# A change to a kernel

A Trainium2 kernel in raw Bass. Each change is traced through the code before it is run; then its result is given, and at the end why.

## The inputs

From the reference program:

~~~python
kernel_name = 'mk_gnn_preln_d4_gnn_r16_7fd9a1'
~~~

The reference program's inputs, by name, type and shape:

~~~text
x: float32 [6250, 256]
src: int32 [100000]
dst: int32 [100000]
edge_type_2: int32 [100000]
L0_gnn_W_in: float32 [256, 256]
L0_gnn_b_in: float32 [256]
L0_gnn_W_agg: float32 [3, 256, 256]
L0_gnn_W_self: float32 [3, 256, 256]
L0_gnn_b_hid: float32 [3, 256]
L0_gnn_W_out: float32 [256, 256]
L0_gnn_b_out: float32 [256]
L1_gnn_W: float32 [256, 256]
L1_gnn_att_src: float32 [8, 32]
L1_gnn_att_dst: float32 [8, 32]
L1_gnn_bias: float32 [256]
L1_gnn_gamma: float32 [256]
L1_gnn_beta: float32 [256]
L2_gnn_W0: float32 [256, 256]
L2_gnn_b0: float32 [256]
L2_gnn_g0: float32 [256]
L2_gnn_beta0: float32 [256]
L2_gnn_W1: float32 [256, 256]
L2_gnn_b1: float32 [256]
L2_gnn_g1: float32 [256]
L2_gnn_beta1: float32 [256]
L3_gnn_W_rel: float32 [2, 256, 256]
L3_gnn_b_rel: float32 [2, 256]
L3_gnn_W_ih: float32 [1024, 256]
L3_gnn_b_ih: float32 [1024]
L3_gnn_b_hh: float32 [1024]
L3_gnn_W1: float32 [128, 256]
L3_gnn_b1: float32 [128]
L3_gnn_W2: float32 [128, 128]
L3_gnn_b2: float32 [128]
L3_gnn_W3: float32 [256, 128]
L3_gnn_b3: float32 [256]
~~~

## The kernel

This version passes the check below. Parts that the changes do not touch are left out, as marked.

~~~python
from contextlib import ExitStack
import concourse.bass as bass
from concourse import mybir
F32 = mybir.dt.float32
I32 = mybir.dt.int32
I16 = mybir.dt.int16
BF16 = mybir.dt.bfloat16
ALU = mybir.AluOpType
ACT = mybir.ActivationFunctionType
AX = mybir.AxisListType.X
P = 128
LN_EPS = 1e-5
SLOPE = 0.2
def build(nc, io, out):
    N, D = io["x"].shape
    E = io["src"].shape[0]
    HEADS, DH = io["L1_gnn_att_src"].shape
    T = -(-N // P)
    NP = T * P
    C = -(-E // P)
    EP = C * P
    STEPS = C + T - 1
    U = 10
    HALF = U // 2
    TURNS = STEPS // U
    assert TURNS * U == STEPS
    SB = -(-(STEPS + HALF) // P)
# ... lines 28 to 30 left out
    GW = D + HEADS
# ... lines 32 to 34 left out
    H2 = D // 2
    Q = D // P
    ctx = ExitStack()
    with ctx:
        def sb(name, shape, dt=F32):
            return ctx.enter_context(nc.sbuf_tensor(name, shape, dt))
        sems = {}
        def sem(name):
            if name not in sems:
                sems[name] = ctx.enter_context(nc.semaphore(name))
            return sems[name]
        def dram(name, shape, dt=F32):
            return nc.dram_tensor(name, shape, dt).ap()
# ... lines 48 to 60 left out
        idx_rel = sb("idx_rel", [P, SB * P], I16)
# ... lines 62 to 64 left out
        READ, WRITE, ROWS, WROTE = HALF, HALF + 1, HALF + 2, HB + HALF
# ... lines 66 to 71 left out
        hbuf = sb("hbuf", [P, B, D])
        hT = sb("hT", [P, B * Q, P])
        tbuf = sb("tbuf", [P, B, GW])
        xb = sb("xb", [P, B, D])
        rb = sb("rb", [P, B, D])
        wbuf = sb("wbuf", [P, Q, 1152])
        gat_ring = [ring[:, 0:HALF, :], ring[:, HALF:U, :], tbuf[:, 0:HALF, :],
                    hbuf[:, :, :].rearrange("p j d -> p (j d)")[:, 0:HALF * GW].rearrange("p (u c) -> p u c", c=GW)]
        pbuf = sb("pbuf", [P, 1536])
        iota_row = sb("iota_row", [P, P])
        ident = sb("ident", [P, P])
# ... lines 83 to 111 left out
        at = [0]
# ... lines 113 to 144 left out
        come, done, tiles_read, tiles_same = (place(TURNS + T + 1)[0:1, :] for _ in range(4))
        zrows = xb[:, 0, :]
        before = hbuf[:, 0, 0:P]
        psum = ctx.enter_context(nc.psum_tensor("psum", [P, 8, 512], F32))
        psT = psum[:, 0:4, :].rearrange("p b (f c) -> p (b f) c", c=P)
        BANKS = 4
# ... lines 151 to 153 left out
        LOADS = {
            "in": ([("W_in", io["L0_gnn_W_in"]), ("agg", io["L0_gnn_W_agg"][0]), ("self", io["L0_gnn_W_self"][0])],
                   [("b_in", io["L0_gnn_b_in"]), ("b_hid", io["L0_gnn_b_hid"][0])]),
            "l0": ([("agg", io["L0_gnn_W_agg"][1]), ("self", io["L0_gnn_W_self"][1])], [("b_hid", io["L0_gnn_b_hid"][1])]),
            "l1": ([("agg", io["L0_gnn_W_agg"][2]), ("self", io["L0_gnn_W_self"][2])], [("b_hid", io["L0_gnn_b_hid"][2])]),
            "l2": ([("W_out", io["L0_gnn_W_out"]), ("W_gat", io["L1_gnn_W"])],
                   [("b_out", io["L0_gnn_b_out"]), ("att_src", io["L1_gnn_att_src"].rearrange("h d -> (h d)")),
                    ("att_dst", io["L1_gnn_att_dst"].rearrange("h d -> (h d)"))]),
            "ga": ([("W0", io["L2_gnn_W0"])],
                   [("bias", io["L1_gnn_bias"]), ("gamma", io["L1_gnn_gamma"]), ("beta", io["L1_gnn_beta"]), ("b_next", io["L2_gnn_b0"])]),
            "s0": ([("W1", io["L2_gnn_W1"])],
                   [("b_next", io["L2_gnn_b1"]), ("g", io["L2_gnn_g0"]), ("beta", io["L2_gnn_beta0"])]),
            "s1": ([("R0", io["L3_gnn_W_rel"][0]), ("R1", io["L3_gnn_W_rel"][1])],
# ... lines 167 to 173 stand in the diff
            at = 0
            for name, ap in ws:
                W[ph, name] = at
                at += ap.shape[1]
            at = 0
            for name, ap in rs:
                R[ph, name] = at
# ... lines 181 to 194 stand in the diff
            return pbuf[:, R[ph, name]:R[ph, name] + n]
        def over_batch(ap):
            return ap.unsqueeze(1).broadcast_to([P, B, ap.shape[1]])
        def heads(ap):
            return ap.rearrange("p (h d) -> p h d", h=HEADS)
        block = ctx.enter_context(nc.Block())
        PASSES = ["in", "l0", "l1", "l2", "ga", "s0", "s1"]
        SLOT_PHASES = ["l0", "l1", "s0", "fi"]
        STORES = [0 if ph in SLOT_PHASES else K for ph in PASSES[:-1]] + [2 * K]
        STORED = {ph: 1 + sum(STORES[:g]) for g, ph in enumerate(PASSES)}
# ... lines 205 to 207 left out
        TABLE_OF = [tables[n] for n in (0, 1, 0, 0, 0, 1, 0)]
# ... lines 209 to 216 left out
        def count(units, k, unit, items=1, j=None):
# ... lines 218 to 224 left out
        GAT = PASSES.index("l2")
# ... lines 226 to 241 left out
            with eng.Fori(0, GAT_TURNS) as i:
                run(i * 4 + FIRST, 4, FIRST)
            run(HALVES - FINAL, FINAL, HALVES - FINAL)
        TAIL = 3
# ... lines 246 to 252 stand in the diff
        def slot_count(units, ph, n, unit=None):
            names = units[ph] if units else [None]
            before = sum(len(units.get(p, [])) if units else 1 for p in SLOT_PHASES[:SLOT_PHASES.index(ph)]) * NS
            return n * len(names) + (before + names.index(unit) + 1)
        LAYERS = ["1", "2", "3"]
# ... lines 258 to 265 stand in the diff
            eng.load([reg], left_row[0:1, o, 4 * T - 1:4 * T])
            with eng.If(eng.snap(reg) < BY_TURNS):
                with eng.Fori(0, BY_TURNS) as m:
                    if regs:
                        eng.load(regs, left_row[0:1, o, bass.ds(m * 4 + first, len(regs))])
                    slot(m + TURNS, *([eng.snap(r, min_val=0, max_val=BY_TURNS if first else SPARE + n) for n, r in enumerate(regs)] if regs else [None, None]))
            with eng.Else():
                skip()
            for j in range(TAIL):
                slot(TURNS + BY_TURNS + j, BY_TURNS + j, BY_TURNS + j)
        def both(*fs):
            def f(*args):
                for g in fs:
                    g(*args)
# ... lines 280 to 285 left out
        def _(sp):
            def load_params(ph):
                ws, rs = LOADS[ph]
                done = sem(ph + "_params")
                for name, ap in ws:
                    n = ap.shape[1]
                    sp.dma_start(wbuf[:, :, W[ph, name]:W[ph, name] + n], ap.rearrange("(q p) n -> p q n", p=P)).then_inc(done, 16)
                for name, ap in rs:
                    n = ap.shape[0]
                    sp.dma_start(pbuf[:, R[ph, name]:R[ph, name] + n],
                                 ap.unsqueeze(0).broadcast_to([P, n])).then_inc(done, 16)
            def rows(ap, k, first=0):
                return tiled(ap)[:, bass.ds(k * B + first, B), :]
            sp.dma_start(res[0:N, :], io["x"]).then_inc(sem("x_copied"), 16)
            sp.wait_ge(sem("pads_set"), 1)
            for n, a in enumerate((io["src"], io["dst"], io["edge_type_2"])):
# ... lines 302 to 305 left out
                sp.dma_start(edges[whole:whole + 1, n, 0:E - whole * C], a[whole * C:E].unsqueeze(0)).then_inc(sem("edges"), 16)
# ... lines 307 to 311 left out
            def chunk_ends(o):
                sp.dma_start(last_rec, recs[o][:, P - 1:P].rearrange("c o -> o c"), allow_slow_non_contiguous=True).then_inc(sem("last_rec"), 16)
            def step_tiles(o):
# ... lines 315 to 318 left out
                sp.dma_start(tile_row, tile_row_dram[o].rearrange("s p -> (s p)").unsqueeze(0)).then_inc(sem("tile_row"), 16)
# ... lines 320 to 322 left out
            sp.dma_start(xb[:], rows(res, 0)).then_inc(sem("in_x"), 16)
            step_tiles(BY_DST)
            def first(k, more):
                if more:
                    sp.wait_ge(sem("in_h"), k * B + B)
                    sp.dma_start(xb[:], rows(res, k + 1)).then_inc(sem("in_x"), 16)
                sp.wait_ge(sem("taken_act"), count(TABLES, k, "in_tab", B))
                sp.dma_start(rows(tables[0], k), tbuf[:, :, 0:D]).then_inc(sem("stored"), 16)
            def settled(ph):
                if ph in SLOT_PHASES:
                    sp.wait_ge(sem("slot_taken"), 1 + slot_count(SLOT_P, ph, NS - 1, SLOT_P[ph][-1]))
# ... lines 334 to 338 left out
            def slots_out(ph):
                g, s = PASSES.index(ph) - 1, SLOT_PHASES.index(ph)
                def out(n, tile, stored, at):
                    sp.wait_ge(sem("slot_rows"), slot_count(None, ph, n))
                    sp.dma_start(tiled(TABLE_OF[g + 1])[:, bass.ds(tile, 1), :], tbuf[:, 0:1, 0:D]).then_inc(sem(stored), 16)
                    sp.wait_ge(sem(stored), at)
                    sp.sem_inc(sem("slot_out"), 1)
# ... lines 346 to 354 left out
                more_slots(sp, slot_regs[0], ORDER[g], slot, lambda: sp.sem_inc(sem("slot_out"), BY_TURNS), slot_regs)
# ... lines 356 to 364 left out
            def l2(k, more):
                sp.wait_ge(sem("l2_res"), k + 1)
                sp.dma_start(rows(res, k), rb[:]).then_inc(sem("l2_rstored"), 16)
                if more:
                    sp.wait_ge(sem("l2_rstored"), k * 16 + 16)
                    sp.dma_start(rb[:], rows(res, k + 1)).then_inc(sem("l2_r"), 16)
                sp.wait_ge(sem("taken_act"), count(TABLES, k, "l2_tab", B))
                sp.dma_start(rows(gat_table, k), tbuf[:]).then_inc(sem("stored"), 16)
            settled("l1")
            load_params("l2")
            sp.dma_start(rb[:], rows(res, 0)).then_inc(sem("l2_r"), 16)
            batches(sp, l2)
            def ga_own(k, more):
                if more:
                    sp.wait_ge(sem("ga_own"), k * 4 + 1)
                    sp.dma_start(tbuf[:], rows(gat_table, k + 1)).then_inc(sem("ga_xh"), 16)
            def ga(k, more):
                sp.wait_ge(sem("ga_x2"), k * B + B)
                sp.dma_start(rows(res, k), xb[:]).then_inc(sem("ga_rstored"), 16)
                if more:
                    sp.dma_start(rb[:], rows(res, k + 1)).then_inc(sem("ga_r"), 16)
                sp.wait_ge(sem("taken_act"), count(TABLES, k, "ga_tab", B))
                sp.dma_start(rows(tables[0], k), tbuf[:, :, 0:D]).then_inc(sem("stored"), 16)
# ... lines 388 to 391 left out
            sp.dma_start(tbuf[:], rows(gat_table, 0)).then_inc(sem("ga_xh"), 16)
            sp.dma_start(rb[:], rows(res, 0)).then_inc(sem("ga_r"), 16)
# ... lines 394 to 398 left out
            def s1(k, more):
                sp.wait_ge(sem("s1_x3"), k * B + B)
                sp.dma_start(rows(res, k), xb[:]).then_inc(sem("s1_rstored"), 16)
                if more:
                    sp.dma_start(rb[:], rows(res, k + 1)).then_inc(sem("s1_r"), 16)
                for r in range(2):
                    sp.wait_ge(sem(f"s1_m{r}"), k * B + B)
                    sp.dma_start(rows(rel_table, k, r * T), tbuf2 if r else tbuf[:, :, 0:D]).then_inc(sem("stored"), 16)
            settled("s0")
            load_params("s1")
            sp.wait_ge(sem("ga_rstored"), 16 * K)
            sp.dma_start(rb[:], rows(res, 0)).then_inc(sem("s1_r"), 16)
            batches(sp, s1)
            settled("s1")
            sp.wait_ge(sem("s1_rstored"), 16 * K)
            load_params("fi")
            done = sem("fi_params")
# ... lines 416 to 422 stand in the diff
                sp.dma_start(rb[:, 1:2, :], tiled(res)[:, bass.ds(tile, 1), :]).then_inc(sem(where + "_res"), 16)
                sp.wait_ge(sem(where + "_res"), at)
                sp.sem_inc(sem("slot_res"), 1)
                sp.wait_ge(sem("fi_y"), slot_done("fi_y", "fi", n))
                if isinstance(tile, int) and tile == T - 1:
                    sp.dma_start(out[(T - 1) * P:N, :], tbuf[0:LAST, 0, 0:D]).then_inc(sem(where + "_out"), 16)
                else:
                    sp.dma_start(out_t[:, bass.ds(tile, 1), :], tbuf[:, 0:1, 0:D]).then_inc(sem(where + "_out"), 16)
                sp.wait_ge(sem(where + "_out"), at)
                sp.sem_inc(sem("slot_out"), 1)
# ... lines 433 to 445 left out
        def _(pool):
# ... lines 447 to 482 left out
            for g, ph in enumerate(PASSES):
# ... lines 484 to 490 left out
                if ph in SLOT_PHASES:
                    pool.wait_ge(sem("slot_out"), 1 + slot_count(None, ph, NS - 1))
                else:
                    pool.wait_ge(sem("stored"), 16 * ALL_STORED[ph])
                tab = {GAT: gat_table, len(PASSES) - 1: rel_table}.get(g, TABLE_OF[g][0:NP, :])
                def gather(n, r):
# ... lines 497 to 500 left out
                    for u in range(HALF):
                        to = gat_ring[r][:, u, :] if g == GAT else ring[:, r % 2 * HALF + u, 0:D]
# ... lines 503 to 510 left out
        def _(pe):
            regs = [pe.alloc_register(f"pe_tile{u}") for u in range(4 * HB)]
            def unit(k, unit, w, n, ready=None, src=hbuf, kt=Q, hT_of=None):
                def transposed(j):
                    if ready in PRODUCT_UNITS:
                        pe.wait_ge(sem("taken_dve"), FREE + count(PRODUCTS, k, ready, B, j))
                    else:
                        pe.wait_ge(sem(ready), k * B + (j + 1))
                    pe.wait_ge(sem("acts_hT"), count(TRANSPOSED, k, unit, B, j))
                    for q in range(kt):
                        last = nc.tensor.transpose(psum[:, j % BANKS, q * P:(q + 1) * P], src[:, j, q * P:(q + 1) * P], ident[:])
                    last.then_inc(sem("acts_T"), 1)
                def product(j):
                    pe.wait_ge(sem("acts_hT"), FREE + count(TRANSPOSED, k, hT_of or unit, B, j))
                    pe.wait_ge(sem("taken_dve"), count(PRODUCTS, k, unit, B, j))
                    for q in range(kt):
                        last = nc.tensor.matmul(psum[:, 4 + j % BANKS, 0:n], hT[:, j * Q + q, :], w(q),
                                                start=(q == 0), stop=(q == kt - 1))
                    last.then_inc(sem("product"), 1)
                for j in range(B):
                    if not hT_of:
# ... lines 532 to 535 left out
                    product(j)
            def cols(at, n):
                return lambda q: wbuf[:, q, at:at + n]
            def slot_T(ph, unit, ready, src, kt=Q):
                def f(n, *_):
# ... lines 541 to 573 stand in the diff
                if ph:
                    pe.wait_ge(sem(ph + "_params"), 16 * NLOADS[ph])
                    pe.wait_ge(sem("turn_row"), ORDER[g] + 1)
                def turn(i, last):
                    for u in range(U):
                        if u in front:
                            front[u](i)
                        if last and u in back:
                            back[u](i - 1)
                        pe.wait_ge(sem(f"gathered{u}"), i * 16 + 16 * (filled(g, u // HALF) + 1))
                        pe.wait_ge(sem("onehot"), i * U + (ONEHOTS[g] + u + 1))
                        pe.wait_ge(sem("summed"), i * U + (STEPS * g + u + 1))
                        nc.tensor.matmul(psum[:, u % GB, 0:w], onehot[:, u, :], ring[:, u, 0:w],
                                         start=True, stop=True).then_inc(sem("mm"), 1)
                turn(0, False)
                with pe.Fori(1, TURNS) as i:
                    turn(i, True)
                if ph:
                    for u in sorted(back):
                        back[u](TURNS - 1)
                    def skip():
# ... lines 595 to 601 stand in the diff
                                             stop=True).then_inc(sem(name), BY_TURNS)
                    def all_of(n, *tiles):
                        for u in sorted(front):
                            front[u](n)
                        for u in sorted(back):
                            back[u](n)
                    more_slots(pe, regs[0], ORDER[g], all_of, skip)
            HC = C // 2
            def chunk_bounds(o):
                pe.wait_ge(sem("bound_row"), o + 1)
                for b in range(2):
                    last = nc.tensor.matmul(psum[:, b, 0:HC], ones[0:1, :], bound_row[:, b * HC:(b + 1) * HC], start=True, stop=True)
                last.then_inc(sem("bound_mm"), 1)
            def step_tables(o):
                for a in range(2):
# ... lines 617 to 619 left out
                    for s in range(SB):
                        last = nc.tensor.transpose(psT[:, s, :], edge_f[:, a, s, :], ident[:])
                    last.then_inc(sem("edge_T"), 1)
# ... lines 623 to 627 left out
            nc.tensor.matmul(psum[:, 3, 0:T], ones[:], counts, start=True, stop=True).then_inc(sem("count_mm"), 1)
            step_tables(BY_DST)
            pe.wait_ge(sem("in_params"), 16 * NLOADS["in"])
# ... lines 631 to 639 left out
            pe.wait_ge(sem("l2_params"), 16 * NLOADS["l2"])
            pe.wait_ge(sem("w_att"), 2 * Q)
# ... lines 642 to 645 left out
            nc.tensor.transpose(psum[0:HEADS, 0, 0:P], amax[:], ident[:]).then_inc(sem("amax_T"), 1)
            pe.wait_ge(sem("gdiag"), 1)
            nc.tensor.matmul(psum[:, 1, 0:HEADS], ones[0:HEADS, :], gdiag[:], start=True, stop=True).then_inc(sem("gmax_mm"), 1)
            g = GAT
            pe.wait_ge(sem("dst_tab"), 1)
            def onehots_T(n, r):
                pe.wait_ge(sem("onehot"), n * HALF + (ONEHOTS[g] + HALF))
                for v in range(HALF):
                    last = nc.tensor.transpose(ps_oh[:, v, :], onehot[:, r * HALF + v, :], ident[:])
                last.then_inc(sem("oh_T"), 1)
# ... lines 656 to 658 left out
            def logits(n, tiles):
# ... lines 660 to 664 left out
                for v in range(HALF):
                    last = nc.tensor.matmul(ps_log[:, v, :], onehot_t[:, v, :],
                                            dst_tab[:, bass.ds(nc.tensor.snap(tiles[v], min_val=0, max_val=T - 1), 1), :].rearrange("p t h -> p (t h)"),
                                            start=True, stop=True)
                last.then_inc(sem("log_mm"), 1)
# ... lines 670 to 697 left out
            pe.wait_ge(sem("ga_params"), 16 * NLOADS["ga"])
            with pe.Fori(0, K) as k:
                unit(k, "ga_tab", cols(W["ga", "W0"], D), D, "ga_ln_h")
            edge_pass(4, D, "s0", {}, {1: slot_T("s0", "tab", "slot_h", hbuf[:, 0, :]), 3: slot_P("s0", "tab", cols(W["s0", "W1"], D), D)})
            edge_pass(5, D)
            pe.wait_ge(sem("s1_params"), 16 * NLOADS["s1"])
            with pe.Fori(0, K) as k:
                unit(k, "s1_u0", cols(W["s1", "R0"], D), D, "s1_ln_h")
# ... lines 706 to 716 stand in the diff
                def rows(j):
                    if j == 0:
                        act.wait_ge(sem("stored"), k * 16 + 16 * STORED[table])
                    act.wait_ge(sem("product"), count(PRODUCTS, k, unit, B, j))
                    nc.scalar.copy(tbuf[:, j, 0:n], psum[:, 4 + j % BANKS, 0:n]).then_inc(sem("taken_act"), 1)
                for j in range(B + 2):
                    if j < B:
                        act.wait_ge(sem("acts_T"), count(TRANSPOSED, k, unit, B, j))
                        nc.scalar.copy(hT[:, j * Q:j * Q + kt, :].rearrange("p q c -> p (q c)"),
                                       psum[:, j % BANKS, 0:kt * P]).then_inc(sem("acts_hT"), 1)
# ... lines 727 to 732 left out
            def ln_relu(k, ph, done):
# ... lines 734 to 736 left out
                for j in range(B):
                    nc.scalar.activation(hbuf[:, j, :], xb[:, j, :], ACT.Relu, bias=nmr[:, j:j + 1],
                                         scale=rstd[:, j:j + 1]).then_inc(sem(done), 1)
            def on_tiles(k, ready, to, of, func, done, n=D, tiles=range(B)):
                for j in tiles:
                    if ready in PRODUCT_UNITS:
                        act.wait_ge(sem("taken_dve"), FREE + count(PRODUCTS, k, ready, B, j))
                    else:
                        act.wait_ge(sem(ready), k * B + (j + 1))
                    nc.scalar.activation(to[:, j, 0:n], of[:, j, 0:n], func).then_inc(sem(done), 1)
            def put_indices(n, r, g, idx):
                static = isinstance(n, int) and n < 4
                act.wait_ge(sem("mm"), U + STEPS * g if static else n * HALF + (U + STEPS * g - 3 * HALF))
                nc.scalar.copy(idx_slot[:, r * HALF:(r + 1) * HALF], idx[:, bass.ds(n * HALF, HALF)]).then_inc(sem("idx_ready"), 1)
            def slot_take_T(ph, unit):
                def f(n, *_):
# ... lines 753 to 778 stand in the diff
                    act.wait_ge(sem("slot_out"), slot_count(None, ph, n))
                    act.wait_ge(sem("slot_P"), slot_count(SLOT_P, ph, n, unit))
                    nc.scalar.copy(tbuf[:, 0, 0:w], psum[:, BANK_P, 0:w]).then_inc(sem("slot_rows"), 1)
                return f
            left = act.alloc_register("act_left")
            columns = iter(range(64))
            def edge_pass(g, idx, ph=None, slot=([], []), sems=()):
                if ph:
                    act.wait_ge(sem("turn_row"), ORDER[g] + 1)
                for n in range(4):
                    put_indices(n, n, g, idx)
                def turn(i, at):
                    for h in range(2):
                        for behind, f in slot[h]:
                            if not isinstance(i, int) or i >= behind:
                                f(i - behind)
                        if not isinstance(i, int) or 2 * i + 4 + h < HALVES:
                            put_indices(i * 2 + (4 + h), at + h, g, idx)
                for i in range(2):
                    turn(i, i % 2 * 2)
                with act.Fori(1, TURNS // 2 - 1) as i:
                    turn(i * 2, 0)
                    turn(i * 2 + 1, 2)
                for i in range(TURNS // 2 * 2 - 2, TURNS):
                    turn(i, i % 2 * 2)
                if ph:
                    for behind, f in slot[0] + slot[1]:
                        if behind:
                            f(TURNS - 1)
                    def skip():
                        for name, times in sems:
                            at = next(columns)
                            nc.scalar.copy(act_carrier[:, at:at + 1], part[:]).then_inc(sem(name), BY_TURNS * times)
                    def all_of(n, *tiles):
                        for now in range(2):
                            for behind, f in slot[0] + slot[1]:
                                if behind == now:
                                    f(n)
                    more_slots(act, left, ORDER[g], all_of, skip)
            def step_tables(o):
                for a, to in enumerate((idx_by_src if o == BY_SRC else idx_rel, node_loc[:, o, :])):
                    act.wait_ge(sem("edge_T"), 2 * o + a + 1)
                    for f in range(0, SB, 4):
                        n = min(4, SB - f)
                        last = nc.scalar.copy(to[:, f * P:(f + n) * P], psT[:, f:f + n, :].rearrange("p f c -> p (f c)"))
                    last.then_inc(sem("edge_T_read"), 1)
# ... lines 825 to 843 left out
            def take_onehots(n):
                act.wait_ge(sem("oh_T"), n + 1)
                nc.scalar.copy(onehot_t[:, 0:4, :], ps_oh[:, 0:4, :])
                nc.scalar.copy(onehot_t[:, 4:HALF, :], ps_oh[:, 4:HALF, :]).then_inc(sem("oh_t"), 1)
            def weights(n, r):
                act.wait_ge(sem("z_less"), n + 1)
                nc.scalar.activation(z_under[:], zlog[:], ACT.Relu, scale=-1.0).then_inc(sem("z_under"), 1)
# ... lines 851 to 865 left out
            def squares(k):
                act.wait_ge(sem("bv_dev"), k + 1)
                for j in range(B):
                    if not isinstance(k, int):
                        act.wait_ge(sem("bv_mm"), k * B + (j + 1 - B))
                    nc.scalar.activation(hbuf[:, j, :], xb[:, j, :], ACT.Square).then_inc(sem("bv_rows"), 1)
# ... lines 872 to 888 left out
            def s1(k, more):
                ln_relu(k, "s1b", "s1_ln_h")
                take_T(k, "s1_u0")
                for r, u in enumerate((hbuf, hbuf2)):
                    on_tiles(k, f"s1_u{r}", u, u, ACT.Relu, f"s1_relu{r}")
                    if more and r == 0:
                        ln_sqrt(k + 1, "s1")
                for r, v in enumerate((tbuf, tbuf2)):
                    take_T(k, f"s1_v{r}")
                    if more and r == 0:
                        silu(k + 1, "s1", xb)
                    on_tiles(k, f"s1_v{r}", v, v, ACT.Relu, f"s1_m{r}")
# ... lines 901 to 914 stand in the diff
            regs = [dve.alloc_register(f"dve_tile{u}") for u in range(4 * HB)]
            def then(ins, name, value=1):
                ins.then_inc(sem(name), 1)
                dve.wait_ge(sem(name), value)
# ... lines 919 to 926 left out
            def once(ins):
                once_n[0] += 1
                then(ins, "dve_once", once_n[0])
            def tile_stats(j):
                V.bn_stats(st[:, j, :], xb[:, j, :]).then_inc(sem("ln_st"), 1)
            def ln_rstd(k, ph):
                dve.wait_ge(sem("ln_st"), count(NORMS, k, ph, B))
                V.reg_add(norms[ph], norms[ph], 1)
                for j in range(B):
                    last = V.bn_aggr(mv[:, j, :], st[:, j, :])
# ... lines 937 to 944 left out
            def ln_bias(k, ph):
                V.scalar_tensor_tensor(out=nmr[:], in0=mv[:, :, 0], scalar=-1.0, in1=rstd[:], op0=ALU.mult,
                                       op1=ALU.mult).then_inc(sem("ln_bias"), 1)
            def take(k, unit, f, also=None):
                for j in range(B):
# ... lines 950 to 953 left out
                    f(j, psum[:, 4 + j % BANKS, :]).then_inc(sem("taken_dve"), 1)
# ... lines 955 to 960 left out
            def mean_and_own(k, ph, tiles=range(B)):
                for j in tiles:
                    t = bass.ds(k * B + j, 1)
                    V.scalar_tensor_tensor(out=xb[:, j, :], in0=acc[:, t, 0:D].rearrange("p t c -> p (t c)"), scalar=rdeg[:, t],
                                           in1=own_at(k, j), op0=ALU.mult, op1=ALU.add).then_inc(sem(ph + "_pre"), 1)
# ... lines 966 to 968 left out
            def add_sums(step, g, bank, tile, w, wait=True):
# ... lines 970 to 973 left out
                V.tensor_tensor(a, a, psum[:, bank, 0:w], ALU.add).then_inc(sem("summed"), 1)
# ... lines 975 to 984 left out
            def slot_pre(ph, g, degrees=False):
                def f(n, r, w):
                    dve.wait_ge(sem("summed"), summed_at[0])
                    dve.wait_ge(sem("slot_h"), slot_count(None, ph, n))
                    if degrees:
                        then(V.tensor_scalar(deg[:, 0:1], acc[:, bass.ds(r, 1), D], 1.0, None, op0=ALU.max), "deg", n * 3 + 1)
                        then(V.reciprocal(deg[:, 1:2], deg[:, 0:1]), "deg", n * 3 + 2)
                        then(copied(rdeg[:, bass.ds(r, 1)], deg[:, 1:2]), "deg", n * 3 + 3)
                    V.scalar_tensor_tensor(out=xb[:, 0, :], in0=tile_of(acc, r)[:, 0:D], scalar=rdeg[:, bass.ds(r, 1)],
                                           in1=tile_of(own, r), op0=ALU.mult, op1=ALU.add).then_inc(sem("slot_pre"), 1)
                return f
            def slot_ln(ph, norm):
                def f(n, r, w):
                    dve.wait_ge(sem("slot_pre"), slot_count(None, ph, n))
                    at = slot_count(SLOT_LN, ph, n, norm)
                    V.bn_stats(st[:, 0, :], xb[:, 0, :]).then_inc(sem("slot_st"), 1)
                    dve.wait_ge(sem("slot_st"), at)
                    V.reg_add(slot_norms, slot_norms, 1)
                    then(V.bn_aggr(mv[:, 0, :], st[:, 0, :]), "slot_mv", at)
                    V.tensor_scalar_add(mv[:, 0, 1:2], mv[:, 0, 1:2], LN_EPS).then_inc(sem("slot_ve"), 1)
                return f
            def slot_affine(ph, norm, g, b):
                def f(n, r, w):
                    dve.wait_ge(sem("slot_sd"), slot_count(SLOT_LN, ph, n, norm))
                    at = slot_count(SLOT_AFFINE, ph, n, norm)
                    then(V.reciprocal(rstd[:, 0:1], sd[:, 0:1]), "slot_hat", at * 3 - 2)
                    x = xb[:, 0, :]
                    then(V.tensor_scalar(x, x, mv[:, 0, 0:1], rstd[:, 0:1], op0=ALU.subtract, op1=ALU.mult), "slot_hat", at * 3 - 1)
                    then(V.tensor_tensor(x, x, g, ALU.mult), "slot_hat", at * 3)
                    V.tensor_tensor(x, x, b, ALU.add).then_inc(sem("slot_n"), 1)
                return f
            def slot_zero(ph):
                def f(n, r, w):
                    dve.wait_ge(sem("slot_pre"), slot_count(None, ph, n))
                    a = tile_of(acc.bitcast(I32), r)
                    V.tensor_scalar(a, a, 0, None, op0=ALU.bitwise_and).then_inc(sem("slot_zero"), 1)
                return f
            def slot_own(ph, unit, at, b):
                def f(n, r, w):
                    dve.wait_ge(sem("slot_rows"), slot_count(None, ph, n))
                    V.tensor_tensor(tile_of(own, w), psum[:, BANK_P, at:at + D], b, ALU.add).then_inc(sem("slot_taken"), 1)
# ... lines 1026 to 1028 left out
            def edge_pass(g, w, ph=None, front={}, back={}, sems=()):
                norms_done(g)
                for u in range(HALF):
                    make_onehot(g, u, u)
                if g in ZEROED:
                    dve.wait_ge(sem("acc_zero"), ZEROED.index(g) + 1)
                else:
                    last = PASSES[g]
                    dve.wait_ge(sem("slot_zero"), 1 + slot_count(None, last, NS - 1))
                    dve.wait_ge(sem("slot_taken"), 1 + slot_count(SLOT_P, last, NS - 1, SLOT_P[last][-1]))
                if ph:
                    dve.wait_ge(sem(ph + "_params"), 16 * NLOADS[ph])
                def turn(i, last):
                    tiles = step_tiles(ORDER[g], i * 2, 2)
                    for u in range(U):
                        if u in front:
                            summed_at[0] = i * U + (GB + STEPS * g + u)
                            front[u](i, V.snap(regs[READ], min_val=0, max_val=SPARE), None)
                        if last and u in back:
                            back[u](i - 1, None, V.snap(regs[WROTE], min_val=0, max_val=SPARE + 1))
                        make_onehot(g, i * U + (u + HALF), (u + HALF) % U)
                        add_sums(i * U + u, g, u % GB, (tiles[0] + tiles[1])[u], w)
                turn(0, False)
                with dve.Fori(1, TURNS) as i:
                    turn(i, True)
                dve.wait_ge(sem("summed"), GB + STEPS * (g + 1))
                if ph:
                    summed_at[0] = GB + STEPS * (g + 1)
                    V.load([regs[0]], turn_row[0:1, ORDER[g], (TURNS - 1) * 2 * HB + WRITE:(TURNS - 1) * 2 * HB + WRITE + 1])
                    for u in sorted(back):
                        back[u](TURNS - 1, None, V.snap(regs[0], min_val=0, max_val=SPARE + 1))
                    def skip():
                        for name, times in sems:
                            at = next(columns)
                            V.memset(carrier[:, at:at + 1], 0.0).then_inc(sem(name), BY_TURNS * times)
                    def all_of(n, *tiles):
                        if ph != "fi":
                            dve.wait_ge(sem("slot_zero"), slot_count(None, ph, n))
                        for stage in (front, back):
                            for u in sorted(stage):
                                stage[u](n, *tiles)
                    more_slots(V, regs[0], ORDER[g], all_of, skip, regs[1:3])
# ... lines 1071 to 1077 left out
            V.memset(carrier[:, 8:9], 0.0).then_inc(sem("slot_hT"), 1)
            V.memset(carrier[:, 9:10], 0.0).then_inc(sem("slot_taken"), 1)
            V.memset(carrier[:, 10:11], 0.0).then_inc(sem("slot_out"), 1)
            V.memset(carrier[:, 14:15], 0.0).then_inc(sem("layer_taken"), 1)
# ... lines 1082 to 1100 left out
            HC = C // 2
# ... lines 1102 to 1115 left out
            def step_tables(o):
# ... lines 1117 to 1121 left out
                for s in range(SB):
                    last = V.tensor_scalar(edge_f[:, 1, s, :], edge_i[:, s, :], tile_base[:, s:s + 1], None, op0=ALU.subtract)
# ... lines 1124 to 1172 left out
                def f(k):
                    return lambda j, ps: V.tensor_tensor(own_at(k, j), ps[:, D:2 * D], row(ph, "b_hid"), ALU.add)
# ... lines 1175 to 1201 left out
                def f(j, ps):
                    t = bass.ds(k * B + j, 1)
                    copied(a_own[:, t, :].rearrange("p t h -> p (t h)"), ps[:, D:GW])
                    return copied(dst_tab[:, t, 0:HEADS].rearrange("p t h -> p (t h)"), ps[:, GW:GW + HEADS])
# ... lines 1206 to 1349 left out
            def ln_affine(k, ph, j):
# ... lines 1351 to 1353 left out
                V.tensor_tensor(xb[:, j, :], xb[:, j, :], row(ph, "beta"), ALU.add).then_inc(sem(ph + "_n"), 1)
            hats = {"s1": 0}
            dve.wait_ge(sem("s1_params"), 16 * NLOADS["s1"])
# ... lines 1357 to 1361 left out
            def s1(k, more):
# ... lines 1363 to 1371 left out
                for r, v in enumerate((tbuf, tbuf2)):
# ... lines 1373 to 1376 left out
                    take(k, f"s1_v{r}", lambda j, ps: V.tensor_tensor(v[:, j, 0:D], ps[:, 0:D], row("s1", f"b{r}"), ALU.add),
# ... lines 1378 to 1382 left out
                ln_affine(0, "s1", j)
            dve.wait_ge(sem("s1_r"), 16)
            for j in range(B):
                x3_stats(0, j)
# ... lines 1387 to 1423 stand in the diff
    import concourse.bacc as _bacc
    from concourse import mybir as _mybir
    from concourse.bass_utils import run_bass_kernel_spmd as _run
    nc = _bacc.Bacc("TRN2", target_bir_lowering=False, num_devices=1)
    arrays, io = {}, {}
    for name, value in inputs.items():
# ... lines 1430 to 1434 left out
        io[name] = nc.dram_tensor("in_" + name, a.shape, _mybir.dt.from_np(a.dtype), kind="ExternalInput").ap()
# ... lines 1436 to 1438 left out
~~~

## The check

Each version is built for the chip and then run in the instruction-level simulator with its race detector on. The run must end, and the outputs must be finite and agree with the reference within bounds. A version can fail by a data race, a semaphore race, a deadlock, NaN or inf, wrong values, a read of memory that it has not written, or a refusal by the build. The simulator fills memory that was never written with NaN and refuses most reads of bytes that still belong to an earlier tile.

## Change 1, to the kernel above

~~~diff
--- before.py
+++ after.py
@@ -167,7 +167,7 @@
                    [("g", io["L2_gnn_g1"]), ("beta", io["L2_gnn_beta1"]),
                     ("b0", io["L3_gnn_b_rel"][0]), ("b1", io["L3_gnn_b_rel"][1])]),
             "fi": ([("ih", io["L3_gnn_W_ih"])],
-                   [("bi", io["L3_gnn_b_ih"]), ("b1", io["L3_gnn_b1"]), ("b2", io["L3_gnn_b2"]), ("b3", io["L3_gnn_b3"])]),
+                   [("b3", io["L3_gnn_b3"])]),
         }
         W, R, NLOADS = {}, {}, {}
         for ph, (ws, rs) in LOADS.items():
@@ -181,14 +181,13 @@
                 at += ap.shape[0]
             NLOADS[ph] = len(ws) + len(rs)
         W1_AT = 4 * D
-        NLOADS["fi"] += 4
         w2 = onehot_t[:, 0, :]
         w3 = tbuf[:, 3, 0:D]
-        bhh = hbuf[:, 3:7, :]
-        fi_sums, fi_state, fi_1 = (hbuf[:, n, :] for n in range(3))
-        fi_cell, fi_o, fi_3 = (xb[:, n, :] for n in range(3))
-        fi_g = rb[:, 0, :]
-        fi_2 = tbuf[:, 1, 0:H2]
+        bias_at = [D + n for n in (0, 4 * Q, 8 * Q, 8 * Q + 1)]
+        b_ih, b_hh, b_1, b_2 = (pbuf[:, a:a + n] for a, n in zip(bias_at, (4 * Q, 4 * Q, 1, 1)))
+        NLOADS["fi"] += 7
+        fi_sums, fi_state, fi_1, fi_2 = hbuf[:, 0, :], hbuf[:, 1, :], hbuf[:, 2, 0:P], hbuf[:, 3, 0:P]
+        fi_i, fi_g, fi_o, fi_cell, fi_3 = (xb[:, n, :] for n in range(5))
         hbuf2 = ring[:, 0:B, 0:D]
         tbuf2 = onehot[:, :, :].rearrange("p u e -> p (u e)")[:, 0:B * D].rearrange("p (j d) -> p j d", d=D)
         def row(ph, name, n=D):
@@ -246,7 +245,7 @@
         BY_TURNS = T - TAIL
         NS = TURNS + BY_TURNS + TAIL
         SLOT_T = {"l0": ["tab"], "l1": ["tab"], "s0": ["tab"], "fi": ["i"]}
-        SLOT_P = {"l0": ["tab"], "l1": ["tab"], "s0": ["tab"], "fi": ["i", "g", "o"]}
+        SLOT_P = {"l0": ["tab"], "l1": ["tab"], "s0": ["tab"], "fi": ["ig", "o"]}
         SLOT_LN = {"s0": ["z"]}
         SLOT_AFFINE = {"s0": ["z"]}
         BANK_T, BANK_P = 5, 6
@@ -258,8 +257,6 @@
         BANK_LAYERS = 7
         def layer_count(n, unit):
             return n * len(LAYERS) + (LAYERS.index(unit) + 1)
-        def bank_P(unit):
-            return BANK_LAYERS if unit in LAYERS else BANK_T if unit == "g" else BANK_P
         def slot_done(name, ph, n):
             return n + 1 if name.startswith(ph + "_") else slot_count(None, ph, n)
         def more_slots(eng, reg, o, slot, skip, regs=None, first=0):
@@ -416,7 +413,8 @@
             sp.dma_start(wbuf[:, :, W1_AT:W1_AT + H2], io["L3_gnn_W1"].rearrange("(q p) n -> p q n", p=P)).then_inc(done, 16)
             sp.dma_start(w2, io["L3_gnn_W2"]).then_inc(done, 16)
             sp.dma_start(w3, io["L3_gnn_W3"]).then_inc(done, 16)
-            sp.dma_start(bhh, io["L3_gnn_b_hh"].rearrange("(a d) -> a d", d=D).unsqueeze(0).broadcast_to([P, 4, D])).then_inc(done, 16)
+            for to, of in ((b_ih, io["L3_gnn_b_ih"]), (b_hh, io["L3_gnn_b_hh"]), (b_1, io["L3_gnn_b1"]), (b_2, io["L3_gnn_b2"])):
+                sp.dma_start(to, of.rearrange("(a p) -> p a", p=P), allow_slow_non_contiguous=True).then_inc(done, 16)
             out_t = out[0:(T - 1) * P, :].rearrange("(t p) c -> p t c", p=P)
             g = len(PASSES) - 1
             def result(n, tile, where, at):
@@ -541,33 +539,36 @@
                     pe.wait_ge(sem(ready), (1 if ready == "slot_h" else 0) + slot_done(ready, ph, n))
                     pe.wait_ge(sem("slot_hT"), slot_count(SLOT_T, ph, n, unit))
                     if len(SLOT_P[ph]) > 1:
-                        pe.wait_ge(sem("slot_taken"), slot_count(SLOT_P, ph, n, unit))
+                        pe.wait_ge(sem("slot_taken"), slot_count(SLOT_P, ph, n, SLOT_P[ph][0]))
                     for q in range(kt):
                         last = nc.tensor.transpose(psum[:, BANK_T, q * P:(q + 1) * P], src[:, q * P:(q + 1) * P], ident[:])
                     last.then_inc(sem("slot_T"), 1)
                 return f
-            def slot_P(ph, unit, w, cols_n, hT_of=None):
+            def slot_P(ph, unit, w, cols_n):
                 def f(n, *_):
-                    pe.wait_ge(sem("slot_hT"), 1 + slot_count(SLOT_T, ph, n, hT_of or unit))
-                    pe.wait_ge(sem("slot_taken"), slot_count(SLOT_P, ph, n, unit) - (1 if hT_of else 0))
+                    pe.wait_ge(sem("slot_hT"), 1 + slot_count(SLOT_T, ph, n, unit))
+                    pe.wait_ge(sem("slot_taken"), slot_count(SLOT_P, ph, n, unit))
                     for q in range(Q):
-                        last = nc.tensor.matmul(psum[:, bank_P(unit), 0:cols_n], hT[:, q, :], w(q), start=(q == 0), stop=(q == Q - 1))
+                        last = nc.tensor.matmul(psum[:, BANK_P, 0:cols_n], hT[:, q, :], w(q), start=(q == 0), stop=(q == Q - 1))
                     last.then_inc(sem("slot_P"), 1)
                 return f
-            def layer_T(unit, ready, src, kt):
+            def gates_P(unit, bank, gates):
                 def f(n, *_):
-                    pe.wait_ge(sem(ready), n + 1)
+                    pe.wait_ge(sem("slot_hT"), 1 + slot_count(SLOT_T, "fi", n, "i"))
+                    pe.wait_ge(sem("slot_taken"), slot_count(SLOT_P, "fi", n, SLOT_P["fi"][0]))
+                    for b, at in enumerate(gate * D + m * P for gate in gates for m in range(Q)):
+                        for q in range(Q):
+                            last = nc.tensor.matmul(psum[:, bank, b * P:(b + 1) * P], wbuf[:, q, at:at + P], hT[:, q, :],
+                                                    start=(q == 0), stop=(q == Q - 1))
+                    last.then_inc(sem("slot_P"), 1)
+                return f
+            def layer_P(unit, pairs, cols_n):
+                def f(n, *_):
+                    if unit == "1":
+                        pe.wait_ge(sem("fi_state"), n + 1)
                     pe.wait_ge(sem("layer_taken"), layer_count(n, unit))
-                    for q in range(kt):
-                        last = nc.tensor.transpose(psum[:, BANK_LAYERS, q * P:(q + 1) * P], src[:, q * P:(q + 1) * P], ident[:])
-                    last.then_inc(sem("layer_T"), 1)
-                return f
-            def layer_P(unit, w, cols_n, kt):
-                def f(n, *_):
-                    pe.wait_ge(sem("layer_hT"), layer_count(n, unit))
-                    at = Q * (1 + LAYERS.index(unit))
-                    for q in range(kt):
-                        last = nc.tensor.matmul(psum[:, BANK_LAYERS, 0:cols_n], hT[:, at + q, :], w(q), start=(q == 0), stop=(q == kt - 1))
+                    for q, (a, b) in enumerate(pairs):
+                        last = nc.tensor.matmul(psum[:, BANK_LAYERS, 0:cols_n], a, b, start=(q == 0), stop=(q == len(pairs) - 1))
                     last.then_inc(sem("layer_P"), 1)
                 return f
             def edge_pass(g, w, ph=None, front={}, back={}):
@@ -595,7 +596,7 @@
                         names = [name for name, units in (("slot_T", SLOT_T), ("slot_P", SLOT_P)) for _ in units[ph]]
                         if ph == "fi":
                             pe.wait_ge(sem("layer_taken"), 1 + layer_count(TURNS - 1, LAYERS[-1]))
-                            names += ["layer_T", "layer_P"] * len(LAYERS)
+                            names += ["layer_P"] * len(LAYERS)
                         pe.wait_ge(sem("slot_taken"), 1 + slot_count(SLOT_P, ph, TURNS - 1, SLOT_P[ph][-1]))
                         for n, name in enumerate(names):
                             nc.tensor.matmul(psum[:, 7, 511 - n:512 - n], ident[:], ident[:, 0:1], start=True,
@@ -706,11 +707,9 @@
                 unit(k, "s1_u1", cols(W["s1", "R1"], D), D, hT_of="s1_u0")
                 for r, src in enumerate((hbuf, hbuf2)):
                     unit(k, f"s1_v{r}", cols(W["s1", f"R{r}"], D), D, f"s1_relu{r}", src)
-            gate = lambda unit, n: slot_P("fi", unit, cols(n * D, D), D, "i")
-            edge_pass(6, D, "fi", {1: slot_T("fi", "i", "fi_sums", fi_sums), 2: slot_P("fi", "i", cols(0, D), D), 3: gate("g", 2), 4: gate("o", 3)},
-                      {1: layer_T("1", "fi_state", fi_state, Q), 2: layer_P("1", cols(W1_AT, H2), H2, Q),
-                       4: layer_T("2", "fi_relu1", fi_1, 1), 5: layer_P("2", lambda q: w2, H2, 1),
-                       7: layer_T("3", "fi_relu2", fi_2, 1), 8: layer_P("3", lambda q: w3, D, 1)})
+            edge_pass(6, D, "fi", {2: slot_T("fi", "i", "fi_sums", fi_sums), 4: gates_P("ig", BANK_P, (0, 2)), 5: gates_P("o", BANK_T, (3,))},
+                      {3: layer_P("1", [(wbuf[:, q, W1_AT:W1_AT + H2], fi_state[:, q * P:(q + 1) * P]) for q in range(Q)], P),
+                       6: layer_P("2", [(w2, fi_1)], P), 8: layer_P("3", [(fi_2, w3)], D)})
         @block.scalar
         def _(act):
             def take_T(k, unit, kt=Q, table=None, n=D, also=None):
@@ -753,26 +752,29 @@
                     act.wait_ge(sem("slot_T"), slot_count(SLOT_T, ph, n, unit))
                     nc.scalar.copy(hT[:, 0:Q, :].rearrange("p q c -> p (q c)"), psum[:, BANK_T, 0:Q * P]).then_inc(sem("slot_hT"), 1)
                 return f
-            def layer_take_T(unit, kt):
-                def f(n, *_):
-                    act.wait_ge(sem("layer_T"), layer_count(n, unit))
-                    at = Q * (1 + LAYERS.index(unit))
-                    nc.scalar.copy(hT[:, at:at + kt, :].rearrange("p q c -> p (q c)"), psum[:, BANK_LAYERS, 0:kt * P]).then_inc(sem("layer_hT"), 1)
-                return f
             def slot_sqrt(ph, norm):
                 def f(n, *_):
                     act.wait_ge(sem("slot_ve"), slot_count(SLOT_LN, ph, n, norm))
                     nc.scalar.activation(sd[:, 0:1], mv[:, 0, 1:2], ACT.Sqrt).then_inc(sem("slot_sd"), 1)
                 return f
-            def slot_act(ph, ready, to, of, func, done, unit=None):
+            def slot_act(ph, ready, to, of, func, done):
                 def f(n, *_):
-                    if unit in LAYERS:
-                        act.wait_ge(sem("layer_taken"), 1 + layer_count(n, unit))
-                    elif unit:
-                        act.wait_ge(sem("slot_taken"), 1 + slot_count(SLOT_P, ph, n, unit))
-                    else:
-                        act.wait_ge(sem(ready), slot_count(SLOT_AFFINE, ph, n, "z") if ready == "slot_n" else slot_done(ready, ph, n))
+                    act.wait_ge(sem(ready), slot_count(SLOT_AFFINE, ph, n, "z") if ready == "slot_n" else slot_done(ready, ph, n))
                     nc.scalar.activation(to, of, func).then_inc(sem(done), 1)
+                return f
+            def gates(unit, bank, kinds):
+                def f(n, *_):
+                    act.wait_ge(sem("slot_P"), slot_count(SLOT_P, "fi", n, unit))
+                    for b, (gate, func, to) in enumerate(kinds):
+                        for m in range(Q):
+                            last = nc.scalar.activation(to[:, m * P:(m + 1) * P], psum[:, bank, (b * Q + m) * P:(b * Q + m + 1) * P], func,
+                                                        bias=b_ih[:, gate * Q + m:gate * Q + m + 1])
+                    last.then_inc(sem("slot_taken"), 1)
+                return f
+            def layer(unit, to, b):
+                def f(n, *_):
+                    act.wait_ge(sem("layer_P"), layer_count(n, unit))
+                    nc.scalar.activation(to, psum[:, BANK_LAYERS, 0:P], ACT.Relu, bias=b).then_inc(sem("layer_taken"), 1)
                 return f
             def slot_table(ph, unit, w=D):
                 def f(n, *_):
@@ -901,14 +903,12 @@
             ln_sqrt(0, "s1")
             silu(0, "s1", xb)
             batches(act, s1)
-            def on_product(unit, buf, func, done):
-                return slot_act("fi", None, buf, buf, func, done, unit)
-            edge_pass(6, idx_rel, "fi", ([(0, slot_take_T("fi", "i")), (1, layer_take_T("1", Q)), (0, on_product("i", fi_cell, ACT.Sigmoid, "fi_si")),
-                                          (1, on_product("1", fi_1[:, 0:H2], ACT.Relu, "fi_relu1")),
-                                          (0, on_product("g", fi_g, ACT.Tanh, "fi_tg")), (1, layer_take_T("2", 1))],
-                                         [(0, on_product("o", fi_o, ACT.Sigmoid, "fi_so")), (1, on_product("2", fi_2, ACT.Relu, "fi_relu2")),
-                                          (0, slot_act("fi", "fi_cell", fi_cell, fi_cell, ACT.Tanh, "fi_tc")), (1, layer_take_T("3", 1))]),
-                      tuple((name, 1) for name in ("fi_si", "fi_so", "fi_tg", "fi_tc", "fi_relu1", "fi_relu2", "slot_hT") + ("layer_hT",) * len(LAYERS)))
+            act.wait_ge(sem("fi_bias"), 1)
+            edge_pass(6, idx_rel, "fi", ([(1, slot_act("fi", "fi_cell", fi_cell, fi_cell, ACT.Tanh, "fi_tanh")), (0, slot_take_T("fi", "i")),
+                                          (1, layer("1", fi_1, b_1))],
+                                         [(0, gates("ig", BANK_P, ((0, ACT.Sigmoid, fi_i), (2, ACT.Tanh, fi_g)))),
+                                          (0, gates("o", BANK_T, ((3, ACT.Sigmoid, fi_o),))), (1, layer("2", fi_2, b_2))]),
+                      (("fi_tanh", 1), ("slot_hT", 1), ("slot_taken", len(SLOT_P["fi"])), ("layer_taken", 2)))
         @block.vector
         def _(dve):
             V = nc.vector
@@ -1387,37 +1387,26 @@
             batches(dve, s1)
             dve.wait_ge(sem("stored"), 16 * ALL_STORED["s1"])
             dve.wait_ge(sem("fi_params"), 16 * NLOADS["fi"])
-            once(V.tensor_tensor(pbuf[:, 0:4 * D].rearrange("p (a d) -> p a d", a=4),
-                                 pbuf[:, 0:4 * D].rearrange("p (a d) -> p a d", a=4), bhh, ALU.add))
+            V.tensor_tensor(b_ih, b_ih, b_hh, ALU.add).then_inc(sem("fi_bias"), 1)
             def fi_take_sums(n, r, w):
                 dve.wait_ge(sem("summed"), summed_at[0])
                 copied(fi_sums, tile_of(acc, r)[:, 0:D]).then_inc(sem("fi_sums"), 1)
-            def fi_take(unit, to, at, n_cols):
-                def f(n, r, w):
-                    if unit in LAYERS:
-                        dve.wait_ge(sem("layer_P"), layer_count(n, unit))
-                    else:
-                        dve.wait_ge(sem("slot_P"), slot_count(SLOT_P, "fi", n, unit))
-                    V.tensor_tensor(to[:, 0:n_cols], psum[:, bank_P(unit), 0:n_cols], pbuf[:, at:at + n_cols],
-                                    ALU.add).then_inc(sem("layer_taken" if unit in LAYERS else "slot_taken"), 1)
-                return f
-            def fi_product(ready, to, a, b):
-                def f(n, r, w):
-                    for name in ready:
-                        dve.wait_ge(sem(name), slot_done(name, "fi", n))
-                    V.tensor_tensor(to, a, b, ALU.mult).then_inc(sem("fi_cell" if to is fi_cell else "fi_state"), 1)
-                return f
+            def fi_cells(n, r, w):
+                dve.wait_ge(sem("slot_taken"), 1 + slot_count(SLOT_P, "fi", n, "ig"))
+                V.tensor_tensor(fi_cell, fi_i, fi_g, ALU.mult).then_inc(sem("fi_cell"), 1)
+            def fi_states(n, r, w):
+                dve.wait_ge(sem("fi_tanh"), n + 1)
+                dve.wait_ge(sem("slot_taken"), 1 + slot_count(SLOT_P, "fi", n, "o"))
+                V.tensor_tensor(fi_state, fi_o, fi_cell, ALU.mult).then_inc(sem("fi_state"), 1)
             def fi_result(n, r, w):
+                dve.wait_ge(sem("layer_P"), layer_count(n, "3"))
                 dve.wait_ge(sem("slot_out"), slot_count(None, "fi", n))
-                fi_take("3", fi_3, R["fi", "b3"], D)(n, r, w)
+                V.tensor_tensor(fi_3, psum[:, BANK_LAYERS, 0:D], row("fi", "b3"), ALU.add).then_inc(sem("layer_taken"), 1)
                 dve.wait_ge(sem("layer_taken"), 1 + layer_count(n, "3"))
                 dve.wait_ge(sem("slot_res"), n + 1)
                 V.tensor_tensor(tbuf[:, 0, 0:D], fi_3, rb[:, 1, :], ALU.add).then_inc(sem("fi_y"), 1)
-            edge_pass(6, D, "fi", {0: fi_take_sums, 3: fi_take("i", fi_cell, 0, D), 4: fi_take("g", fi_g, 2 * D, D), 5: fi_take("o", fi_o, 3 * D, D),
-                                   7: fi_product(("fi_si", "fi_tg"), fi_cell, fi_cell, fi_g), 9: fi_product(("fi_tc", "fi_so"), fi_state, fi_o, fi_cell)},
-                      {3: fi_take("1", fi_1, R["fi", "b1"], H2), 6: fi_take("2", fi_2, R["fi", "b2"], H2), 9: fi_result},
-                      tuple((name, 1) for name in ("fi_sums", "fi_cell", "fi_state", "fi_y") + ("slot_taken",) * len(SLOT_P["fi"])
-                            + ("layer_taken",) * len(LAYERS)))
+            edge_pass(6, D, "fi", {0: fi_take_sums, 8: fi_cells}, {1: fi_states, 9: fi_result},
+                      tuple((name, 1) for name in ("fi_sums", "fi_cell", "fi_state", "fi_y", "layer_taken")))
 _TRANSPOSED = ("L2_gnn_W0", "L2_gnn_W1", "L3_gnn_W_rel", "L3_gnn_W_ih", "L3_gnn_W1", "L3_gnn_W2", "L3_gnn_W3")
 def kernel(**inputs):
     import numpy as _np
~~~

### Trace

1. Hunks in order.
- LOADS "fi": row biases shrink to b3.
- Buffers: `bhh` in hbuf goes. `b_ih, b_hh, b_1, b_2` are columns of pbuf from D on. NLOADS gains 7. The fi_* tiles are re-laid over hbuf 0..3 and xb 0..4.
- SLOT_P "fi" becomes ["ig", "o"]; `bank_P` goes.
- sync: four per-partition bias DMAs replace one.
- PE: `gates_P` (banks 6 and 5) and `layer_P` without transposes (bank 7); skip names change.
- ACT: `gates` increments slot_taken twice per slot, `layer` increments layer_taken twice; skip list changes.
- DVE: `fi_cells`, `fi_states`, `fi_result`; its skip list holds one layer_taken.

2. Sizes. wbuf holds 1152 = 4D + H2 columns, which with H2 = D/2 gives D = 256, Q = 2, H2 = 128 = P. b3 occupies pbuf 0..255, b_ih 256..263, b_hh 264..271, b_1 272, b_2 273, all inside 1536. Loads counted on fi_params: ih and b3, then W1, w2, w3, then four biases: 9. NLOADS is 1 + 1 + 7 = 9. Agreement.

3. Layout. `ap` of 1024 as "(a p) -> p a" gives column gate*2+m, row p. `gates` uses `b_ih[:, gate * Q + m]` on block b*Q+m. PE loads `wbuf[:, q, at:at + P]` with at = gate*256 + m*128 as stationary and `hT[:, q, :]` moving, so the result is [gate dim, node]. The Trainium skill's TensorE page gives lhsT.T @ rhs, which matches. Layer 1 contracts W1 block q with state block q; layer 2 gives w2.T @ fi_1; layer 3 with `(fi_2, w3)` returns to [node, D], as b3 by row requires. Values are sound.

4. Bank 6 receives four 128-column groups, 512 fp32, exactly one bank. Does each `start` spoil a neighbour? The PSUM page says first_mm clears bits of the bank, not data. Each group finishes both q before the next starts, so finished sums stay.

5. Are the new biases written before use? DVE waits fi_params at 144, adds b_hh and increments fi_bias; ACT waits fi_bias >= 1 before its pass. b_1 and b_2 are covered by the same chain. PE waits fi_params itself. SP starts these loads after settled("s1") and s1_rstored, so xb's stores have finished too.

6. Slot counts. Let F be the earlier phases' total; slot_taken starts with one credit. For slot n: slot_T and both gates_P wait F+2n+1, meaning all earlier takes. `gates` ig waits slot_P F+2n+1, o waits F+2n+2. fi_cells waits slot_taken F+2n+2 and fi_states F+2n+3, met by exactly those takes. Bank 5 is rewritten by o only after slot_hT, so the transposes were copied out.

7. Reuse of single tiles. fi_i and fi_g are overwritten by gates(i) after ACT waited fi_cell for i-1 in its first function of that turn: closed. fi_o: gates o(i) needs PE u=5, and PE u=3 waited fi_state for i-1: closed. fi_state of i+1 comes after DVE's fi_result(i), which waited layer_P of layer 3: closed. fi_sums is rewritten after fi_cells, which waited the ig take.

8. Progress in a middle turn: DVE u=0 sums, u=1 state of i-1 (needs tanh i-1, ACT's first act), PE u=2 transpose, u=3 layer 1, u=4 and 5 gates, u=6 layer 2, u=8 layer 3, DVE u=8 cell, u=9 result. ACT's order tanh, take_T, layer 1, gates, layer 2 follows PE's. No cycle appears. In the tail, front then back per slot gives the same chain.

9. layer_taken inside the slots: credit 1, then layer 1 and 2 from ACT and layer 3 from DVE. For n the values run 3n+2, 3n+3, 3n+4; PE waits 3n+1, 3n+2, 3n+3. Each step depends on the former, so two incrementing engines do no harm here.

10. The skip branch: does that chain still hold? Totals: ACT adds 2*BY_TURNS, DVE adds BY_TURNS, 3 per slot in all, so the count is right. Order is another matter. After the turns ACT does tanh, layer 1 and layer 2 for TURNS-1, then `more_slots`: a register load, a branch and `skip()`, whose copies increment `layer_taken` by 2*BY_TURNS. Nothing in it waits on DVE or on layer 3. Meanwhile DVE's fi_result(TURNS-1) issues the fi_3 add with an increment of layer_taken, then `dve.wait_ge(sem("layer_taken"), 1 + layer_count(n, "3"))` = 3*TURNS+1. After layer 2 the count is 3*TURNS. ACT's bulk increment can therefore meet this wait before DVE's own add has completed.

11. Does another wait order them? ACT's last dependency is layer_P of unit 2. Layer 3's matmul and the DVE add come after that, in parallel with ACT's skip. So no. The VectorE page warns that a same-engine read after write without a true semaphore can read stale data; fi_3 is read by the next add. PE's skip has the same weakness: `pe.wait_ge(sem("layer_taken"), 1 + layer_count(TURNS - 1, LAYERS[-1]))` can pass on ACT's increment, and PE then writes column 511-n of bank 7 while DVE may still read that bank. In the removed code DVE alone made all layer_taken increments, including those of skip, so its own order protected both waits.

12. Is skip taken? It runs when left_row's last entry is not below BY_TURNS. The lines that fill left_row are left out. The design has BY_TURNS of the T tiles handled during the turns, so an ordinary graph plausibly leaves nothing over and takes Else. Other skip counters: slot_taken and fi_tanh come from ACT alone, after its own work, and fi_sums, fi_cell, fi_state from DVE alone: in order.

13. Weighing: arithmetic, layout, counts and tile reuse hold. The fault is layer_taken split across two engines in skip, where a wait for DVE's increment can be met by ACT's. The bank 7 overlap and a stale fi_3 are its consequences and depend on timing. The forecast is a semaphore race, with doubt only about whether the drawn graph takes the skip branch.

Verdict before the run: it fails with a semaphore race (chance of passing: 34 in 100).

### Result

The version failed with a data race.

~~~text
PsumBankConflict: PSUM bank conflict (core 0): DVE READ(psum) and the earlier PE WRITE(psum) both use PSUM bank 7, partitions 0-31, and nothing orders them: the earlier instruction is PE instruction #11808 and engine DVE is only synchronized with PE instructions through #11802.
Prior Instruction I-5496 :  PE Matmult out=[dt.float32@psum_set+4090:[[4096, 128], [1, 1]]] in=[dt.float32@ident_set:[[128, 128], [1, 1]], dt.float32@ident_set:[[128, 128], [1, 128]]] start_tensor_calc=True stop_tensor_calc=True tile_size=(128, 128) tile_position=(0, 0)  update:S[layer_P]+=46
Current Instruction I-13223 : DVE TensorTensor wait:S[slot_out]>=479 out=[dt.float32@xb_set+1024:[[1792, 128], [1, 256]]] in=[dt.float32@psum_set+3584:[[4096, 128], [1, 256]], dt.float32@pbuf_set:[[1536, 128], [1, 256]]] op=AluOpType.add  update:S[layer_taken]++1
~~~

## Trying a fix

Steps 10 and 11 found this. PE's #11808 is the last `layer_P` matmul in `skip`, writing bank 7; DVE's add is in `fi_result(TURNS-1)`, synchronized only through #11802. ACT's bulk `layer_taken` let PE pass early. DVE must supply all three bulk increments, after its own add.

~~~diff
--- before.py
+++ after.py
@@ -909,5 +909,5 @@
                                          [(0, gates("ig", BANK_P, ((0, ACT.Sigmoid, fi_i), (2, ACT.Tanh, fi_g)))),
                                           (0, gates("o", BANK_T, ((3, ACT.Sigmoid, fi_o),))), (1, layer("2", fi_2, b_2))]),
-                      (("fi_tanh", 1), ("slot_hT", 1), ("slot_taken", len(SLOT_P["fi"])), ("layer_taken", 2)))
+                      (("fi_tanh", 1), ("slot_hT", 1), ("slot_taken", len(SLOT_P["fi"]))))
         @block.vector
         def _(dve):
@@ -1407,5 +1407,5 @@
                 V.tensor_tensor(tbuf[:, 0, 0:D], fi_3, rb[:, 1, :], ALU.add).then_inc(sem("fi_y"), 1)
             edge_pass(6, D, "fi", {0: fi_take_sums, 8: fi_cells}, {1: fi_states, 9: fi_result},
-                      tuple((name, 1) for name in ("fi_sums", "fi_cell", "fi_state", "fi_y", "layer_taken")))
+                      tuple((name, 1) for name in ("fi_sums", "fi_cell", "fi_state", "fi_y") + ("layer_taken",) * len(LAYERS)))
 _TRANSPOSED = ("L2_gnn_W0", "L2_gnn_W1", "L3_gnn_W_rel", "L3_gnn_W_ih", "L3_gnn_W1", "L3_gnn_W2", "L3_gnn_W3")
 def kernel(**inputs):
~~~

DVE reaches `skip` only after its own wait for 3*TURNS+1, so its bulk increments follow every count that the PE wait needs. The total stays 3*BY_TURNS, so the first tail slot's layer 1 still finds its count. The seven carrier columns are fewer than the ten used before the change. ACT waits nowhere on `layer_taken`, so no cycle is added. The remaining risk is a fault in the tail slots, which the failed run had not reached, or in the final values. Chance of passing: 88 in 100.

The patched version passed the check.

The run confirms that with all three bulk `layer_taken` increments on DVE the check passes; the patched version was not run on a chip. This cures the fault without a new wait: the increments now follow DVE's own add. ACT's skip makes one carrier copy fewer, and DVE's makes two `memset` writes more. The try's word "must" is too strict: a wait in ACT's skip for 3*TURNS+1 on `layer_taken` before its bulk increment would also meet the rule. The printed lines show no other place to mend, since ACT alone makes the "fi" `slot_taken` increments.

## Why change 1 failed

The deciding rule is that of a wait for at least a count: an increment which the wait did not count is safe when it is ordered after the wait or after the increments that the wait counted. For PE's `layer_taken` wait in `skip`, ACT's bulk increment was ordered after neither. Before the change, DVE's program order kept its skip behind its last read of bank 7.

A run on a chip could go wrong too. The Trainium skill's page "PSUM — Partial Sum Buffer" says that a TensorE write and a VectorE read in one bank and quadrant collide when simultaneous, even on disjoint columns, and the read can return wrong data.

The trace in hindsight. Steps 10 and 11 reached the cause. Step 13 went wrong in the kind of failure: it forecast a semaphore race, where the run reported the bank overlap that the step had rightly named as a consequence.

It assumed without checking that the ambiguous wait would be reported first. In `fi_result` the add that reads `psum[:, BANK_LAYERS, 0:D]` comes before DVE's own `layer_taken` wait. The `slot_out` wait also stands ahead of that add and leaves ACT and PE time to run their skips. So the unordered bank access could be met before the wait that guards `fi_3`.

Step 12 left open whether the branch is taken; the bulk `layer_P` matmul in the message shows that it ran.

The other weakness named, DVE's wait on `fi_3` met by ACT's increment, is gone from the patched version too: ACT's skip no longer touches `layer_taken`, and DVE's bulk increments come after that wait.

To carry over. When a change moves some increments of a semaphore to another engine, check each increment, bulk ones in a skip branch included, against every wait for at least a count that does not count it: it is safe when it is ordered after that wait or after the increments that the wait counted. Where the lost order also guards a PSUM bank, look for the first conflicting access before choosing the kind of failure.
